# A change to a kernel

A Trainium2 kernel in Tile for eight cores. Each change is traced through the code before it is run; then its result is given, and at the end why.

## The inputs

From the reference program:

~~~python
kernel_name = 'mk_xattn_seq_d1_seqx_r2_7e8176'
_drawn_inputs = setup_float32
def setup_float32(seed: int=0):
    np.random.seed(seed)
    _w = jnp.asarray
    def _rec_inputs():
        import jax
        import jax.numpy as jnp
        _rk = jax.random.key(0)
        x = -0.000125 + 0.9999 * jax.random.normal(jax.random.fold_in(_rk, 1), (16, 100, 512), jnp.float32)
        _lenS = 100 - jax.random.randint(jax.random.fold_in(_rk, 7), (16,), 0, max(1, 100 // 4) + 1, jnp.int32)
        _lenS2 = 722 - jax.random.randint(jax.random.fold_in(_rk, 8), (16,), 0, max(1, 722 // 4) + 1, jnp.int32)
        _ctx_512P = jax.random.normal(jax.random.fold_in(_rk, 11), (16, 16, 256), jnp.float32)
        _ctx_512c = jax.random.dirichlet(jax.random.fold_in(_rk, 511), 0.3 * jnp.ones((16,), jnp.float32), (16, 722))
        _ctx_512t = jnp.einsum('bsk,bkd->bsd', _ctx_512c, _ctx_512P)
        _ctx_512t = _ctx_512t * jax.lax.rsqrt(jnp.mean(jnp.square(_ctx_512t)) + 1e-12) * 0.953939
        ctx_512 = 0.000227908 + 0.99994 * (_ctx_512t + 0.3 * jax.random.normal(jax.random.fold_in(_rk, 611), (16, 722, 256), jnp.float32))
        return (x, ctx_512)
    x, ctx_512 = _rec_inputs()
    def _L0_xattn_setup():
        import jax, jax.numpy as jnp
        import numpy as np
        B, T, E = (8, 2048, 512)
        M, L = (128, 256)
        EPS = 1e-06
        key = jax.random.key(0)
        ks = jax.random.split(key, 5)
        return {'emb': jax.random.normal(ks[0], (B, T, E), dtype=jnp.float32), 'latent': jax.random.normal(ks[1], (B, M, L), dtype=jnp.float32), 'Wq': jax.random.normal(ks[2], (E, E), dtype=jnp.float32) * (1.0 / np.sqrt(E)), 'bq': jnp.zeros((E,), dtype=jnp.float32), 'Wk': jax.random.normal(ks[3], (L, E), dtype=jnp.float32) * (1.0 / np.sqrt(L)), 'bk': jnp.zeros((E,), dtype=jnp.float32), 'Wv': jax.random.normal(ks[4], (L, E), dtype=jnp.float32) * (1.0 / np.sqrt(L)), 'bv': jnp.zeros((E,), dtype=jnp.float32), 'gamma': jnp.ones((E,), dtype=jnp.float32), 'beta': jnp.zeros((E,), dtype=jnp.float32)}
    _L0_xattn_all = _L0_xattn_setup()
    _L0_xattn_in = {k: v for k, v in _L0_xattn_all.items() if k in ('Wq', 'bq', 'Wk', 'bk', 'Wv', 'bv', 'gamma', 'beta')}
    del _L0_xattn_all
    return {'x': x, 'ctx_512': ctx_512, 'L0_xattn_Wq': _L0_xattn_in['Wq'], 'L0_xattn_bq': _L0_xattn_in['bq'], 'L0_xattn_Wk': _L0_xattn_in['Wk'], 'L0_xattn_bk': _L0_xattn_in['bk'], 'L0_xattn_Wv': _L0_xattn_in['Wv'], 'L0_xattn_bv': _L0_xattn_in['bv'], 'L0_xattn_gamma': _L0_xattn_in['gamma'], 'L0_xattn_beta': _L0_xattn_in['beta']}
def setup_float32(seed=0):
    import zlib
    import numpy as np
    out = dict(_drawn_inputs(seed))
    spreads = {'L0_xattn_bq': (0.0, 0.1),
     'L0_xattn_bk': (0.0, 0.1),
     'L0_xattn_bv': (0.0, 0.1),
     'L0_xattn_gamma': (1.0, 0.2),
     'L0_xattn_beta': (0.0, 0.1)}
    factors = {}
    for name, (base, spread) in spreads.items():
        noise = np.random.default_rng([zlib.crc32(name.encode()), seed]).standard_normal(out[name].shape)
        drawn = base * np.exp(spread * noise) if base else spread * noise
        out[name] = jnp.asarray(drawn.astype(out[name].dtype))
    for name, factor in factors.items():
        out[name] = (out[name] * factor).astype(out[name].dtype)
    return out
def setup_inputs():
    return {k: jnp.asarray(v).astype(jnp.bfloat16) for k, v in setup_float32(0).items()}
~~~

## The kernel

This version passes the check below.

~~~python
import math
from contextlib import ExitStack
import concourse.tile as tile
from concourse import bass, mybir
from concourse.libnrt import PhysicalAddress, logical_to_physical_core_id
from concourse.replica_groups import get_dma_mask_from_physical
FP32 = mybir.dt.float32
BF16 = mybir.dt.bfloat16
AF = mybir.ActivationFunctionType
ALU = mybir.AluOpType
AX = mybir.AxisListType
ET = mybir.EngineType
T, E, L, M, NB = 100, 512, 256, 722, 2
NJ = 6
P = 121
FULL = 120
SCALE = 1.0 / math.sqrt(E)
EPS = 1e-6
def input_shard_spec():
    return {
        "x": (("core_a", "core_b", "hbm"), None, None),
        "ctx_512": (("core_a", "core_b", "hbm"), None, None),
    }
def _phys_of(logical):
    return PhysicalAddress.from_phys(logical_to_physical_core_id(logical))
def kernel(tc: tile.TileContext, ins: dict, outs: list) -> None:
    nc = tc.nc
    with ExitStack() as st:
        _body(nc, tc, ins, outs, st)
def _body(nc, tc, ins, outs, st):
    x, ctx = ins["x"], ins["ctx_512"]
    wq, wk, wv = ins["L0_xattn_Wq"], ins["L0_xattn_Wk"], ins["L0_xattn_Wv"]
    bq, bk, bv = ins["L0_xattn_bq"], ins["L0_xattn_bk"], ins["L0_xattn_bv"]
    gamma, beta = ins["L0_xattn_gamma"], ins["L0_xattn_beta"]
    out = outs[0]
    PS = bass.MemoryType.PSUM
    H = E // 2
    sb = st.enter_context(tc.tile_pool(name="sb", bufs=1))
    ps_t = st.enter_context(tc.tile_pool(name="ps_t", bufs=2, space=PS))
    ps_a = st.enter_context(tc.tile_pool(name="ps_a", bufs=2, space=PS))
    ps_b = st.enter_context(tc.tile_pool(name="ps_b", bufs=2, space=PS))
    ps_y = st.enter_context(tc.tile_pool(name="ps_y", bufs=2, space=PS))
    x_n = sb.tile([T, NB, E], BF16, name="x_n")
    wq_n = [sb.tile([128, 4, 256], BF16, name=f"wq_n{h}") for h in range(2)]
    wk_n = sb.tile([128, 2, E], BF16, name="wk_n")
    wv_n = sb.tile([128, 3, E], BF16, name="wv_n")
    ctx_n = [sb.tile([128, NJ, L], BF16, name=f"ctx_n{b}") for b in range(NB)]
    bq_c = sb.tile([128, 2, 2], BF16, name="bq_c")
    bk_c = sb.tile([128, 2, 2], BF16, name="bk_c")
    gam = sb.tile([T, E], BF16, name="gam")
    bet = sb.tile([T, E], BF16, name="bet")
    ident = sb.tile([128, 128], BF16, name="ident")
    ones = sb.tile([128, 128], BF16, name="ones")
    inv128 = sb.tile([128, 128], BF16, name="inv128")
    junk = sb.tile([128, E], BF16, name="junk")
    gath = [sb.tile([T, 8, E], BF16, name=f"gath{b}") for b in range(NB)]
    coll = st.enter_context(tc.collective(replica_groups=[list(range(8))], shared_outs=[g[:, 1:8, :] for g in gath], sems=8))
    with tc.manual_schedule():
        nc.scalar.preload_act_table_set("natural_log_exp_and_others")
        nc.scalar.dma_start(out=bq_c[:], in_=bq[:].rearrange("(h p i) -> p h i", h=2, i=2))
        nc.scalar.dma_start(out=bk_c[:], in_=bk[:].rearrange("(h p i) -> p h i", h=2, i=2))
        nc.sync.dma_start(out=x_n[:], in_=x.rearrange("b t e -> t b e"))
        nc.vector.memset(ones[:], 1.0)
        nc.vector.memset(wv_n[:, 2, :], 0.0)
        nc.gpsimd.dma_start(out=wv_n[0:1, 2, :], in_=bv[:].rearrange("(o f) -> o f", o=1))
        nc.gpsimd.memset(ident[:], 0.0)
        nc.gpsimd.affine_select(out=ident[:], in_=ident[:], compare_op=ALU.not_equal, fill=1.0,
                                base=0, pattern=[[-1, 128]], channel_multiplier=1)
        nc.vector.memset(inv128[:], 1.0 / 128)
        for b in range(NB):
            nc.vector.memset(ctx_n[b][96:128, 2:NJ, :], 0.0)
        def load_wq(h):
            nc.sync.dma_start(out=wq_n[h][:], in_=wq[:, 256 * h:256 * (h + 1)].rearrange("(k p) f -> p k f", p=128))
        load_wq(0)
        nc.sync.dma_start(out=wk_n[:], in_=wk.rearrange("(c p) f -> p c f", p=128))
        load_wq(1)
        def load_ctx(b, lo, hi):
            nc.sync.dma_start(out=ctx_n[b][0:FULL, lo:hi, :],
                              in_=ctx[b, 0:FULL * NJ, :].rearrange("(p j) l -> p j l", j=NJ)[:, lo:hi, :])
        def load_ctx_rest(b, eng):
            eng.dma_start(out=ctx_n[b][FULL:P, 0:2, :],
                          in_=ctx[b, FULL * NJ:M, :].rearrange("(p j) l -> p j l", p=1))
        load_ctx(0, 0, 3)
        nc.sync.dma_start(out=wv_n[:, 0:2, :], in_=wv.rearrange("(c p) f -> p c f", p=128))
        load_ctx(0, 3, NJ)
        load_ctx_rest(0, nc.gpsimd)
        load_ctx_rest(1, nc.gpsimd)
        load_ctx(1, 0, NJ)
        nc.sync.dma_start(out=gam[:], in_=gamma[:].partition_broadcast(T))
        nc.sync.dma_start(out=bet[:], in_=beta[:].partition_broadcast(T))
        wu = ps_y.tile([128, 512], FP32, name="y")
        def warm(n, dst):
            for i in range(n):
                nc.tensor.matmul(dst[:].rearrange("p (a b) -> p a b", b=128), ones[:],
                                 ones[:].unsqueeze(1).to_broadcast([128, 4, 128]), start=True, stop=True)
        warm(5, wu)
        xT = sb.tile([128, 4, NB, T], BF16, name="xT")
        nms = sb.tile([T, NB], FP32, name="nms")
        x_c = sb.tile([T, NB, E], BF16, name="x_c")
        for b in range(NB):
            pt = ps_t.tile([128, 4, T], BF16, name="pt")
            for k in range(4):
                nc.tensor.transpose(pt[:, k, :], x_n[:, b, k * 128:(k + 1) * 128], ident[:T, :T])
            nc.vector.tensor_copy(xT[:, :, b, :], pt[:])
            nc.scalar.activation(junk[:T], x_n[:, b, :], AF.Copy, scale=-1.0 / E, accum_out=nms[:, b:b + 1])
        for b in range(NB):
            nc.vector.tensor_scalar(x_c[:, b, :], x_n[:, b, :], nms[:, b:b + 1], None, ALU.add)
        qT = sb.tile([128, 4, NB * T], BF16, name="qT")
        pms = {}
        def q_mm(c):
            h, i = divmod(c, 2)
            pool = ps_a if h == 0 else ps_b
            pms[c] = pool.tile([128, NB * T], FP32, name="pa" if h == 0 else "pb")
            for bs in ([slice(0, 1), slice(1, 2)] if h == 0 else [slice(0, 2)]):
                for k in range(4):
                    nc.tensor.matmul(pms[c][:, bs.start * T:bs.stop * T], wq_n[h][:, k, i::2], xT[:, k, bs, :],
                                     start=(k == 0), stop=(k == 3))
            if i == 0:
                nc.vector.tensor_scalar(qT[:, c, :], pms[c][:], bq_c[:, h, i:i + 1], None, ALU.add)
            else:
                nc.scalar.activation(qT[:, c, :], pms[c][:], AF.Identity, bias=bq_c[:, h, i:i + 1])
        cT = [sb.tile([128, 2, NJ, P], BF16, name=f"cT{b}") for b in range(NB)]
        w = [sb.tile([P, NJ, T], BF16, name=f"w{b}") for b in range(NB)]
        wn = [sb.tile([P, NJ, T], BF16, name=f"wn{b}") for b in range(NB)]
        nmx = [sb.tile([P, NJ], FP32, name=f"nmx{b}") for b in range(NB)]
        sm = [sb.tile([P, NJ], FP32, name=f"sm{b}") for b in range(NB)]
        rs = [sb.tile([P, NJ], FP32, name=f"rs{b}") for b in range(NB)]
        wcT = [sb.tile([128, 3, T], BF16, name=f"wcT{b}") for b in range(NB)]
        ss = [sb.tile([T, 2], FP32, name=f"ss{b}") for b in range(NB)]
        sse = [sb.tile([T, 1], FP32, name=f"sse{b}") for b in range(NB)]
        lnv = [sb.tile([T, 1], FP32, name=f"lnv{b}") for b in range(NB)]
        rstd = [sb.tile([T, 1], FP32, name=f"rstd{b}") for b in range(NB)]
        yg = [sb.tile([T, E], BF16, name=f"yg{b}") for b in range(NB)]
        ys, pws, scs = {}, {}, {}
        def ctx_T(b, h, eng):
            pt = ps_t.tile([128, 2, 3, 122], BF16, name="pt")
            hs = slice(3 * h, 3 * h + 3)
            for l in range(2):
                for i in range(3):
                    nc.tensor.transpose(pt[:, l, i, :P], ctx_n[b][:P, 3 * h + i, l * 128:(l + 1) * 128], ident[:P, :P])
            if eng is nc.scalar:
                nc.scalar.copy(cT[b][:, :, hs, :], pt[:, :, :, :P])
            else:
                eng.tensor_copy(cT[b][:, :, hs, :], pt[:, :, :, :P])
        def scores(b, h):
            alt = (b, h) == (1, 0)
            sc = (ps_y if alt else ps_b).tile([P, 3, T], FP32, name="y" if alt else "pb")
            scs[b, h] = sc
            tsl = slice(b * T, (b + 1) * T)
            for l in range(2):
                for i in range(3):
                    nc.tensor.matmul(sc[:, i, :], cT[b][:, l, 3 * h + i, :], qpT[:, l, tsl],
                                     start=(i == 0 and l == 0), stop=False)
            nc.tensor.matmul(sc[:], inv128[:, :P], cb[:, tsl].unsqueeze(1).to_broadcast([128, 3, T]),
                             start=False, stop=True)
        def smax(b, h):
            nc.vector.tensor_reduce(nmx[b][:, 3 * h:3 * h + 3], scs[b, h][:], AX.X, ALU.max, negate=True)
        def sexp(b, h):
            for i in range(3):
                j = 3 * h + i
                nc.scalar.activation(w[b][:, j, :], scs[b, h][:, i, :], AF.Exp, bias=nmx[b][:, j:j + 1],
                                     accum_out=sm[b][:, j:j + 1])
        def recip(b, h):
            hs = slice(3 * h, 3 * h + 3)
            nc.vector.reciprocal(rs[b][:, hs], sm[b][:, hs])
        def snorm(b, h, eng):
            hs = slice(3 * h, 3 * h + 3)
            eng.tensor_tensor(wn[b][:, hs, :], w[b][:, hs, :], rs[b][:, hs].unsqueeze(2).to_broadcast([P, 3, T]),
                              ALU.mult)
        def wctx(b, h):
            if h == 0:
                pws[b, 0] = ps_a.tile([128, T], FP32, name="pa")
                pws[b, 1] = ps_a.tile([128, 2, T], FP32, name="pa")
            for i in range(3):
                j = 3 * h + i
                k = P if j < 2 else FULL
                for l in (1, 2, 0):
                    lhs = ctx_n[b][:k, j, l * 128:(l + 1) * 128] if l < 2 else ones[:k, :128]
                    dst = pws[b, 0][:] if l == 0 else pws[b, 1][:, l - 1, :]
                    nc.tensor.matmul(dst, lhs, wn[b][:k, j, :], start=(j == 0 and l < 2), stop=(j == NJ - 1 and l != 1))
        def y_alloc(b):
            for e in range(2):
                ys[b, e] = (ps_y if b == 0 else ps_t).tile([128, E], FP32, name="y" if b == 0 else "pt")
        def y_res(b):
            if b == 0:
                y_alloc(b)
            for e in range(2):
                nc.tensor.matmul(ys[b, e][:T, :H], ident[:T, :T], x_c[:, b, e * H:(e + 1) * H], start=True, stop=False)
        def evict_w(b):
            if b == 0:
                nc.vector.tensor_copy(wcT[b][:, 1:3, :], pws[b, 1][:])
                nc.vector.tensor_copy(wcT[b][:, 0, :], pws[b, 0][:])
            else:
                nc.scalar.copy(wcT[b][:, 1:3, :], pws[b, 1][:])
                nc.scalar.copy(wcT[b][:, 0, :], pws[b, 0][:])
        def y_val(b):
            for e in range(2):
                es = slice(e * H, (e + 1) * H)
                for l in (1, 2, 0):
                    nc.tensor.matmul(ys[b, e][:T, :H], wcT[b][:, l, :], wv_c[:, l, es], start=False, stop=(l == 0))
        def sq(b, e):
            nc.scalar.activation(junk[:T, :H], ys[b, e][:T, :H], AF.Square, scale=1.0 / math.sqrt(E),
                                 accum_out=ss[b][:, e:e + 1])
        def ygm(b, e):
            nc.vector.tensor_tensor(yg[b][:, e * H:(e + 1) * H], ys[b, e][:T, :H], gam[:, e * H:(e + 1) * H], ALU.mult)
        def sse_(b):
            nc.vector.tensor_scalar(sse[b][:], ss[b][:, 0:1], EPS, None, ALU.add)
        def rstd_(b):
            nc.scalar.activation(lnv[b][:], ss[b][:, 1:2], AF.Ln, bias=sse[b][:])
            nc.scalar.activation(rstd[b][:], lnv[b][:], AF.Exp, scale=-0.5)
        def ln_out(b):
            for e in range(2):
                es = slice(e * H, (e + 1) * H)
                nc.vector.scalar_tensor_tensor(gath[b][:, 0, es], yg[b][:, es], rstd[b][:], bet[:, es], ALU.mult, ALU.add)
        qpT = sb.tile([128, 2, NB * T], BF16, name="qpT")
        cb = sb.tile([128, NB * T], BF16, name="cb")
        wvs = sb.tile([128, 3], FP32, name="wvs")
        wv_c = sb.tile([128, 3, E], BF16, name="wv_c")
        def rowsum_v(c):
            nc.vector.tensor_scalar(wv_c[:, c, :], wv_n[:, c, :], -1.0 / E, None, ALU.mult, ALU.add,
                                    accum_out=wvs[:, c:c + 1])
        q_mm(0)
        q_mm(1)
        rowsum_v(2)
        wkT = sb.tile([128, 4, 2, 128], BF16, name="wkT")
        for h in range(2):
            pt = ps_t.tile([128, 2, 2, 128], BF16, name="pt")
            for i in range(2):
                for l in range(2):
                    nc.tensor.transpose(pt[:, i, l, :], wk_n[:, l, 256 * h + i:256 * (h + 1):2], ident[:])
            if h == 0:
                nc.vector.tensor_copy(wkT[:, 0:2, :, :], pt[:])
            else:
                nc.scalar.copy(wkT[:, 2:4, :, :], pt[:])
        q_mm(2)
        q_mm(3)
        pq = [ps_a.tile([128, NB * T], FP32, name="pa") for l in range(2)]
        def qp_mm(c):
            for l in range(2):
                nc.tensor.matmul(pq[l][:], wkT[:, c, l, :], qT[:, c, :], start=(c == 0), stop=(c == 3))
        pc = ps_y.tile([128, NB * T], FP32, name="y")
        def pc_mm(c):
            h, i = divmod(c, 2)
            nc.tensor.matmul(pc[:], bk_c[:, h, i:i + 1].to_broadcast([128, 128]), qT[:, c, :],
                             start=(c == 0), stop=(c == 3))
        rowsum_v(1)
        ctx_T(0, 0, nc.vector)
        qp_mm(0)
        qp_mm(1)
        qp_mm(2)
        qp_mm(3)
        for c in range(4):
            pc_mm(c)
        nc.scalar.mul(qpT[:, 0, :], pq[0][:], SCALE)
        nc.vector.tensor_scalar(qpT[:, 1, :], pq[1][:], SCALE, None, ALU.mult)
        nc.scalar.mul(cb[:], pc[:], SCALE)
        rowsum_v(0)
        for c in (2, 1, 0):
            nc.gpsimd.tensor_tensor(wv_c[:, c, :], wv_n[:, c, :], wvs[:, c:c + 1].to_broadcast([128, E]), ALU.add)
        for l in range(2):
            pt = ps_t.tile([128, 3, 122], BF16, name="pt")
            for i in range(3):
                nc.tensor.transpose(pt[:, i, :P], ctx_n[0][:P, 3 + i, l * 128:(l + 1) * 128], ident[:P, :P])
            if l == 0:
                nc.vector.tensor_copy(cT[0][:, l, 3:6, :], pt[:, :, :P])
            else:
                nc.scalar.copy(cT[0][:, l, 3:6, :], pt[:, :, :P])
        scores(0, 0)
        smax(0, 0)
        sexp(0, 0)
        ctx_T(1, 0, nc.vector)
        scores(0, 1)
        smax(0, 1)
        sexp(0, 1)
        ctx_T(1, 1, nc.vector)
        scores(1, 0)
        recip(0, 0)
        smax(1, 0)
        sexp(1, 0)
        snorm(0, 0, nc.vector)
        scores(1, 1)
        wctx(0, 0)
        recip(0, 1)
        snorm(0, 1, nc.vector)
        smax(1, 1)
        sexp(1, 1)
        y_alloc(1)
        wctx(0, 1)
        recip(1, 0)
        snorm(1, 0, nc.gpsimd)
        evict_w(0)
        y_res(0)
        y_val(0)
        wctx(1, 0)
        recip(1, 1)
        snorm(1, 1, nc.vector)
        wctx(1, 1)
        sq(0, 0)
        sq(0, 1)
        ygm(0, 0)
        sse_(0)
        ygm(0, 1)
        rstd_(0)
        evict_w(1)
        ln_out(0)
        y_res(1)
        y_val(1)
        sq(1, 0)
        ygm(1, 0)
        sse_(1)
        sq(1, 1)
        rstd_(1)
        ygm(1, 1)
        ln_out(1)
    out_v = out[:, :, :].rearrange("(r b) t e -> b t r e", b=NB)
    pieces = [(0, slice(0, H)), (0, slice(H, E)), (1, slice(0, H)), (1, slice(H, E))]
    for arm in tc.SwitchCoreId([ET.Pool, ET.SP], n=128):
        rank = arm.logical % 8
        pa = [_phys_of(arm.logical - rank + r) for r in range(8)]
        if rank == 0:
            coll.wait_entry_barrier(synchronizes=[])
            n = [bin(get_dma_mask_from_physical(p.phys, arm.pa.phys)).count("1") for p in pa]
            for i, (b, es) in enumerate(pieces):
                if i % 2 == 0:
                    nc.sync.dma_start(out=out_v[b, :, 0, :], in_=gath[b][:, 0, :])
                for g in range(2):
                    lo, hi = (1, 4) if g == 0 else (4, 8)
                    coll.wait_inc(coll.sems[2 * i + g], sum(n[lo:hi]), acquire=[gath[b][:, lo:hi, es]])
                    nc.sync.dma_start(out=out_v[b, :, lo:hi, es], in_=gath[b][:, lo:hi, es])
        else:
            g = 0 if rank < 4 else 1
            for i, (b, es) in enumerate(pieces):
                coll.remote_dma(gath[b][:, rank, es], gath[b][:, 0, es], remote_sem=coll.sems[2 * i + g],
                                pid=pa[0].pnc, routing_id=pa[0].rid,
                                dma_engine_mask=get_dma_mask_from_physical(arm.pa.phys, pa[0].phys))
~~~

## The check

Each version is built for the chip and then run in the instruction-level simulator with its race detector on. The run must end, and the outputs must be finite and agree with the reference within bounds. A version can fail by a data race, a semaphore race, a deadlock, NaN or inf, wrong values, a read of memory that it has not written, or a refusal by the build. The simulator fills memory that was never written with NaN and refuses most reads of bytes that still belong to an earlier tile. Tile gives a tile its slot at its first write; tiles of one tag take their slots in the order in which the code first writes them, while other ready work may be reordered; a deadlock over slots is found when the kernel is built. The race detector takes semaphore waits and drains, with what follows from them, as order. Queue order serves between TensorE's matmuls and transposes, except in the row-tile case below; on another engine it does not order a compute instruction's write after an earlier compute instruction's read, whatever the distance. It also counts as data races, when nothing orders them, two engines on one PSUM bank and 32-partition quadrant, reads included; two matmuls from different row tiles of one tiling mode into one bank and quadrant; and two Pool instructions in which different Q7 cores both read or both write the same 16 partitions, the cores being counted from each operand's start partition. A wait on an engine's compute instruction covers its earlier compute instructions. Most reads of SBUF or PSUM bytes last written under another tensor's name are refused, padding included.

## Change 1, to the kernel above

~~~diff
--- before.py
+++ after.py
@@ -160,13 +160,14 @@
                 j = 3 * h + i
                 nc.scalar.activation(w[b][:, j, :], scs[b, h][:, i, :], AF.Exp, bias=nmx[b][:, j:j + 1],
                                      accum_out=sm[b][:, j:j + 1])
-        def recip(b, h):
-            hs = slice(3 * h, 3 * h + 3)
-            nc.vector.reciprocal(rs[b][:, hs], sm[b][:, hs])
-        def snorm(b, h, eng):
-            hs = slice(3 * h, 3 * h + 3)
-            eng.tensor_tensor(wn[b][:, hs, :], w[b][:, hs, :], rs[b][:, hs].unsqueeze(2).to_broadcast([P, 3, T]),
-                              ALU.mult)
+        def recip(b, lo, hi):
+            nc.vector.reciprocal(rs[b][:, lo:hi], sm[b][:, lo:hi])
+        def snorm(b, lo, hi, eng):
+            if hi - lo == 1:
+                eng.tensor_scalar(wn[b][:, lo, :], w[b][:, lo, :], rs[b][:, lo:hi], None, ALU.mult)
+            else:
+                eng.tensor_tensor(wn[b][:, lo:hi, :], w[b][:, lo:hi, :],
+                                  rs[b][:, lo:hi].unsqueeze(2).to_broadcast([P, hi - lo, T]), ALU.mult)
         def wctx(b, h):
             if h == 0:
                 pws[b, 0] = ps_a.tile([128, T], FP32, name="pa")
@@ -274,26 +275,30 @@
         sexp(0, 1)
         ctx_T(1, 1, nc.vector)
         scores(1, 0)
-        recip(0, 0)
+        recip(0, 0, 3)
         smax(1, 0)
         sexp(1, 0)
-        snorm(0, 0, nc.vector)
+        snorm(0, 0, 3, nc.vector)
         scores(1, 1)
         wctx(0, 0)
-        recip(0, 1)
-        snorm(0, 1, nc.vector)
+        recip(0, 3, 5)
         smax(1, 1)
         sexp(1, 1)
+        snorm(0, 3, 5, nc.vector)
+        recip(0, 5, 6)
         y_alloc(1)
         wctx(0, 1)
-        recip(1, 0)
-        snorm(1, 0, nc.gpsimd)
+        snorm(0, 5, 6, nc.vector)
+        recip(1, 0, 3)
+        snorm(1, 0, 3, nc.gpsimd)
         evict_w(0)
         y_res(0)
         y_val(0)
+        recip(1, 3, 5)
         wctx(1, 0)
-        recip(1, 1)
-        snorm(1, 1, nc.vector)
+        snorm(1, 3, 5, nc.vector)
+        recip(1, 5, 6)
+        snorm(1, 5, 6, nc.vector)
         wctx(1, 1)
         sq(0, 0)
         sq(0, 1)
~~~

### Trace

1. Hunks in order.
 - Hunk 1: `recip(b, h)` becomes `recip(b, lo, hi)` and `snorm(b, h, eng)` becomes `snorm(b, lo, hi, eng)`. A width of 1 now uses `tensor_scalar` with `rs[b][:, lo:hi]` as a per-partition scalar. Buffers are `rs`, `sm`, `w` and `wn`, all SBUF, one slot each.
 - Hunk 2a: for batch 0, second half, `recip(0, 1)` becomes `recip(0, 3, 5)` and `recip(0, 5, 6)`. `snorm(0, 1)` becomes `snorm(0, 3, 5)` and `snorm(0, 5, 6)`, around `smax(1, 1)`, `sexp(1, 1)`, `y_alloc(1)` and `wctx(0, 1)`.
 - Hunk 2b: for batch 1, first half, the calls have the same columns 0..2, with the new signature.
 - Hunk 2c: for batch 1, second half, there are two recips and two snorms, with `recip(1, 3, 5)` moved before `wctx(1, 0)`.
 - No PSUM tag, semaphore or collective line is edited.

2. Legality of the new operands. In `eng.tensor_scalar(wn[b][:, lo, :], w[b][:, lo, :], rs[b][:, lo:hi], None, ALU.mult)` with lo=5, hi=6, the output and input are [121, 100] BF16 in SBUF. The scalar is [121, 1] FP32 in SBUF. The Trainium skill's VectorE page allows a scalar operand that is [P, 1] at its own dtype. Both one-column calls name `nc.vector`, and every operand starts at partition 0, so no mixed-quadrant case arises. Column 5 of `rs` starts at byte 20, a multiple of 4. The operands are legal.

3. The two-column form with lo=3, hi=5 has output `wn[b][:, 3:5, :]` = [121, 2, 100]. Its second input, `rs[b][:, 3:5].unsqueeze(2).to_broadcast([P, 2, 100])`, has the same shape. With lo=0, hi=3 the width is 3, the old shape exactly. The shapes agree.

4. Do the recips find their sums? `sexp(0, 1)` writes `sm[0][:, 3..5]`, one column per `accum_out=sm[b][:, j:j + 1]`. It stands before `ctx_T(1, 1, nc.vector)`, ahead of both `recip(0, 3, 5)` and `recip(0, 5, 6)`. `sexp(1, 0)` writes `sm[1][:, 0..2]` before `recip(1, 0, 3)`. `sexp(1, 1)` writes `sm[1][:, 3..5]` before `recip(1, 3, 5)` and `recip(1, 5, 6)`. Each is a producer earlier in the trace, so Tile draws the edge from ACT to DVE. No sum is read early.

5. Who writes `wn[0]`, and when? The writers in the order of the code are:
 - `snorm(0, 0, 3, nc.vector)` writes columns 0, 1, 2, before `scores(1, 1)`.
 - `snorm(0, 3, 5, nc.vector)` writes columns 3, 4, after `sexp(1, 1)`.
 - `snorm(0, 5, 6, nc.vector)` writes column 5, after `wctx(0, 1)`.

 The readers are `wctx(0, 0)` with j = 0, 1, 2 and `wctx(0, 1)` with j = 3, 4, 5.

6. `wctx(0, 0)`: j=0 and j=1 take k = 121, and j=2 takes k = 120. All three columns were written by `snorm(0, 0, 3)`. This part is covered.

7. `wctx(0, 1)` by hand, in its loop `for i in range(3)`, `j = 3 * h + i`:
 - i=0, j=3, k=120: the moving operand `wn[0][:120, 3, :]` comes from `snorm(0, 3, 5)`. Covered.
 - i=1, j=4, k=120: `wn[0][:120, 4, :]`, same writer. Covered.
 - i=2, j=5, k=120: `wn[0][:120, 5, :]` is read by three matmuls, l = 1, 2, 0. The only line that writes column 5 of `wn[0]` is `snorm(0, 5, 6, nc.vector)`, which is the next call after `wctx(0, 1)`.

8. Could the scheduler put that snorm ahead of the matmuls? Dependencies are taken from access history in the order in which instructions are traced. At the matmul for j=5 there is no earlier write of column 5, so there is no read-after-write edge. The later DVE write is recorded as a write after a read and must wait for those matmuls. The edge therefore fixes the wrong order: read first, then write. No run can give the matmuls the normalised column 5.

9. Could column 5 hold something by another route? `wn` is `[sb.tile([P, NJ, T], BF16, name=f"wn{b}") for b in range(NB)]` in pool `sb` with `bufs=1`, under its own name `wn0`. The printed lines hold no memset of it. `snorm` is the only function writing it. The slot of `wn0` was taken at `snorm(0, 0, 3)`, and that write covers bytes 0 to 599 of each partition's 1200. `snorm(0, 3, 5)` covers 600 to 999. Bytes 1000 to 1199 are unwritten when the matmuls of j=5 read them. The kernel has no loop that would supply an earlier trip's value.

10. What the read does. The bytes read were never written and are filled with NaN. Were the read let through, the matmuls at j=5 would add them into `pws[0, 1]` and `pws[0, 0]`, l=0 and l=2 carrying `stop`. Then `evict_w(0)` would copy them to `wcT[0]`, and `y_val(0)` would spread them over `ys[0, e]` and the batch 0 output. The root is a read of unwritten memory; NaN would only follow from it.

11. Batch 1, for comparison. `snorm(1, 0, 3, nc.gpsimd)` precedes `wctx(1, 0)`, so columns 0..2 are written. `snorm(1, 3, 5)` and `snorm(1, 5, 6)` both precede `wctx(1, 1)`, so columns 3, 4 and 5 are written before it. The split here keeps writer before reader; only batch 0 has the last snorm on the wrong side.

12. PSUM slots. `y_alloc(1)` only calls `tile()`, and a slot is given at first write, in `y_res(1)`, after the last `ctx_T` tile of tag `pt` has been copied out. `ps_a` still gets `pws[0, *]` and then `pws[1, *]`, and `evict_w(0)` stands before `wctx(1, 0)`. The order of first writes under each tag is as before, and each engine keeps the order of its accesses to PSUM tiles, so no slot cycle is added.

13. Pool work: `snorm(1, 0, 3, nc.gpsimd)` covers the same bytes as the old call, and its inputs come from ACT and DVE, with edges. The DVE `snorm(0, 5, 6)` before it touches `wn[0]`, a different tile. No race is added there.

14. Weighing. Operands, shapes, sums, PSUM tags and batch 1 all close. The read of `wn[0][:120, 5, :]` in `wctx(0, 1)` ahead of its sole writer is certain on every schedule. The forecast is a failure at that read of never-written SBUF.

Verdict before the run: it reads memory that it has not written, or goes out of bounds (chance of passing: 2 in 100).

### Result

The version read memory that it had not written, or went out of bounds.

~~~text
concourse.bass_interp.WorkerFailure: Worker process crashed during simulation: 1 (exit code 1), 2 (exit code 1), 3 (exit code 1), 4 (exit code 1), 5 (exit code 1), 6 (exit code 1), 7 (exit code 1), 8 (exit code 1)
Worker 1 raised RuntimeError: Attempt to read data for sbuf tensor wn0_186 (id: 31) accessed memory that's uninitialized
(The other workers' errors are in this exception's `raised`, and on stderr.)
~~~

## Trying a fix

Steps 5, 7 and 9 found this fault. The message's `wn0_186` is `wn[0]`, whose column 5 the j=5 matmuls of `wctx(0, 1)` read before its sole writer, `snorm(0, 5, 6, nc.vector)`. That snorm must stand before `wctx(0, 1)`; all the split calls can stay.

~~~diff
--- before.py
+++ after.py
@@ -288,6 +288,6 @@
         recip(0, 5, 6)
         y_alloc(1)
+        snorm(0, 5, 6, nc.vector)
         wctx(0, 1)
-        snorm(0, 5, 6, nc.vector)
         recip(1, 0, 3)
         snorm(1, 0, 3, nc.gpsimd)
~~~

With the swap, all six columns of `wn[0]` are written before `wctx(0, 0)` or `wctx(0, 1)` reads them, and batch 1 already has that order. The order on DVE and on TensorE stays the same, since the two swapped calls run on different engines. No tile, PSUM tag or first write moves. The remaining risk is a second fault that the crash hid, such as a refusal of the one-column `tensor_scalar`; its operands look legal, so that weighs little. Chance of passing: 94 in 100.

The patched version passed the check.

The pass confirms that moving `snorm(0, 5, 6, nc.vector)` ahead of `wctx(0, 1)` cures the fault, in the simulator; the patched version was not run on a chip. The swap adds no order beyond the data's own: both engines keep their sequences, and every split call stays.

## Why change 1 failed

Deciding rule, from the check's terms: most reads of SBUF bytes never written are refused, a matmul's among them. Tile draws its edges from access history, so a write traced later waits for the read instead of feeding it. Before the change, `snorm(0, 1, nc.vector)` wrote columns 3 to 5 in one call ahead of `wctx(0, 1)`.

A chip would be harmed too: by the code, the product would take whatever SBUF held as the normalised weights of column 5 (not run).

The trace in hindsight. The forecast was right. Step 7 decided it: "The only line that writes column 5 of `wn[0]` is `snorm(0, 5, 6, nc.vector)`, which is the next call after `wctx(0, 1)`." The result bears out step 8, that the write could not be scheduled ahead of the read, and step 14's forecast: the read itself was refused, before any NaN report. The pass of the patched version bears out steps 2 to 4 in the simulator, since it keeps those recips and snorms, and step 11, since batch 1 is as the change left it.

To carry over. When a producer call is split into column ranges and its consumer still loops over the whole range, list for each column the write that precedes the read in traced order; Tile orders a write placed later behind that read.
